# A change to a kernel

A Trainium2 kernel in raw Bass. Each change is traced through the code before it is run; then its result is given, and at the end why.

## The inputs

From the reference program:

~~~python
kernel_name = 'mk_perceiver_d2_seqx_r8_70aa50'
~~~

The reference program's inputs, by name, type and shape:

~~~text
x: float32 [2, 128, 256]
ctx_2048: float32 [2, 2048, 256]
L0_xattn_Wq: float32 [256, 2048]
L0_xattn_Wk: float32 [256, 2048]
L0_xattn_Wv: float32 [256, 2048]
L0_xattn_Wo: float32 [2048, 256]
L0_attn_W_in: float32 [256, 768]
L0_attn_b_in: float32 [768]
L0_attn_W_out: float32 [256, 256]
L0_attn_b_out: float32 [256]
L0_attn_gamma: float32 [256]
L0_attn_beta: float32 [256]
L0_ffn_gate_w: float32 [8, 256]
L0_ffn_expert_w: float32 [8, 256, 256]
L0_ffn_expert_b: float32 [8, 256]
L1_xattn_Wq: float32 [256, 256]
L1_xattn_bq: float32 [256]
L1_xattn_Wkv: float32 [256, 512]
L1_xattn_bkv: float32 [512]
L1_xattn_Wp: float32 [256, 256]
L1_xattn_bp: float32 [256]
L1_ffn_w_gate: float32 [1024, 256]
L1_ffn_w_up: float32 [1024, 256]
L1_ffn_w_down: float32 [256, 1024]
~~~

## The kernel

This version passes the check below. Parts that the changes do not touch are left out, as marked.

~~~python
from collections import defaultdict
from contextlib import ExitStack
from itertools import chain
import numpy as np
import concourse.bass as bass
from concourse import mybir
F32 = mybir.dt.float32
BF16 = mybir.dt.bfloat16
FP16 = mybir.dt.float16
FP8 = mybir.dt.float8e4
I32 = mybir.dt.int32
U32 = mybir.dt.uint32
# ... lines 13 to 15 left out
P = 128
B, S, D = 2, 128, 256
SKV = 2048
KD = D // P
# ... lines 20 to 26 left out
FF = 1024
NF = FF // P
SEG, DIL = 64, 2
MXB = 32
MX_SLICES = 8
MX_SLICE = 3 * D * FF // P // MX_SLICES
# ... lines 33 to 47 left out
LATE = 8
QUARTERS = 4
BLK = 512
NB = KT * P // BLK
CHUNK = 1024
NC = KT * P // CHUNK
HALF = 2048
NH = KT * P // HALF
NT = CHUNK // P
N_UP = 2.0 ** 24
AHEAD = NB + NB // 2
DRAIN = (0, 2, 2, 2, 3, 3, 2, 2, 1, 1, 1, 1)
SECONDS = ((1, 1), (1, 2), (2, 0), (2, 2))
BACK_DVE = 5
DG, DW = 4, 32
PAIRS = H1 // DIL
OWN = S // DIL
SETS = OWN + P + DIL + DG + DIL
SEMAPHORES = """
    x_in wqk_in0 wqk_in1 wvo_in0 wvo_in1 wvo_parts c_in0 c_in1 c_in2 c_in3 late_in0 late_in1 wkv_in bkv_in
    mx_in0 mx_in1 mix_in gate_in expert_in0 expert_in1 expert_in2 wq1_in ahead_in wp1_scaled out_written
    constants ln0 ln1 root0 root1
    xnT_mm xnT_out q_mm q_copied qk_mm qk_hi qk_lo c_hi_act c_hi_pool c_lo cT_mm cT_dve cT_act wkv_hi wkv_lo
    late_hi late_lo late_turned
    scores raw_max max exp e_hi e_lo hi_turned0 hi_turned1 lo_turned0 lo_turned1 pv inv_sum u_out u_hi u_lo u_turned0 u_turned1 uT uT_copied oT oT_out oT_lo
    head_out added
    kv k_biased v_biased v_abs k_steps k_rounded k_pool k_cut k_turned0 k_turned1 mx_steps mx_round mx_done mx_turned
    v_scale_pe v_scale_dve v_rounded_dve v_rounded_pool q_zeros
    mix_pe0 mix_act0 mix_dve0 mix_pool0 ex_pe0 ex_act0 ex_dve0 qu_pe0 qu_act0 qu_dve0
    mix_pe1 mix_act1 mix_dve1 mix_pool1 ex_pe1 ex_act1 ex_dve1 qu_pe1 qu_act1 qu_dve1
    at_pe0 at_act0 at_dve0 at_pool0 at_pe1 at_act1 at_dve1 at_pool1 q_first q_max q_steps q_bias q_second q_exp q_turned00 q_turned01 q_turned10 q_turned11 q_pv q_back q_back_dve q_back_act
    dil_pe0 dil_act0 dil_dve0 ff_pe0 ff_act0 ff_dve0 ff_mid0 ff_half00 ff_half10
    dil_pe1 dil_act1 dil_dve1 ff_pe1 ff_act1 ff_dve1 ff_mid1 ff_half01 ff_half11 ff_pool0 ff_pool1 ex_taken ex_added written
"""
def steps(text):
    return {name: n + 1 for n, name in enumerate(text.split())}
CONSTANTS = steps("zeros ones minus_half ident ident16 ident_fp16 iota iota_f")
V_SCALE_PE = steps("turned inverse")
V_SCALE_DVE = steps("top clamp over diag0 diag1 inverse")
MIX_PE = steps("xT q k v a yT out")
MIX_ACT = (steps("xT k_norm v_norm yT"), steps("xT q k v k_norm v_norm yT out"))
MIX_DVE = (steps("q k v y added"), steps("y"))
MIX_POOL = (steps("gamma beta plus_norm plus_bias turn0 turn1 cos rotated product norms root unit"),
            steps("gamma beta plus_norm plus_bias q k v turn0 turn1 cos rotated product norms root unit added"))
EX_PE = steps("xT gate prod0 prod1 prod2 prod3 prod4 prod5 prod6 prod7 coefT bias")
EX_ACT = steps("xT exp coefT")
EX_DVE = steps("logits best gap where where_f plus_one first second coef0 coef1 coef a0 a1 a2 a3 a4 a5 a6 a7 bias")
QU_PE = steps("xT q qT")
QU_ACT = steps("xT qT0 qT1 qT2 qT3")
QU_DVE = steps("biased amax clamp inverse over up both0 both1")
AT_PE = steps("yT0 out0 yT1 out1")
AT_ACT = steps("yT0 out0 yT1 out1")
AT_DVE = steps("total0 over_total0 over_sum0 total1 over_total1 over_sum1 added1")
AT_POOL = steps("bias added0 added1")
DIL_PE = steps("own xT nat s0 s1 t0 t1 pv")
DIL_ACT = steps("xT nat0 nat1 exp0 exp1 t0 t1")
DIL_DVE = steps("parity apart0 apart1 top0 less0 top1 less1 den inv share over added")
FF_PE = steps("aT g0 u0 g1 u1 g2 u2 g3 u3 mT0 mT1 out")
FF_ACT = (steps("aT tanh0 up0 tanh1 up1 tanh2 up2 tanh3 up3 mT0 mT1"), steps("aT gate0 gate1 gate2 gate3 mT0 mT1"))
FF_POOL = (steps("a_unit a_scaled a_power a_back mid0 mid1 unit0 scaled0 mid2 power0 back0 mid3 unit1 scaled1 power1 back1"),
           steps("unit0"))
MX = steps("amax power scale top bottom up expo units cut")
BLOCKS = (steps("amax clamp over power rounded"), steps("amax clamp over power scaled rounded back"))
BY_POOL = 2
WARM = 10
NORM = steps("cross mix mix_twice experts attend dilated feed")
# ... lines 114 to 121 left out
QU_WOVEN = "norm xT q both qT+copies"
# ... lines 123 to 126 left out
QU_AT = dict(norm=(29, 1), apply=(29, 3), xT=(30, 1), q=(30, 3), both=(31, 0), qT=(31, 2), copies=(31, 3))
# ... lines 128 to 134 left out
def flat(ap):
    names = "abcde"[:len(ap.shape) - 1]
    return ap if len(names) == 1 else ap.rearrange(f"p {' '.join(names)} -> p ({' '.join(names)})")
# ... lines 138 to 147 left out
class Side:
# ... lines 149 to 151 left out
    def upto(self, slot):
        while self.slot is not None and self.slot <= slot:
            self.slot = next(self.program, None)
    def rest(self):
        while self.slot is not None:
# ... lines 157 to 166 left out
class Tiles:
    def __init__(self, nc, stack):
        def sb(name, shape, dt=F32):
            return stack.enter_context(nc.sbuf_tensor(name, shape, dt))
        self.psum = stack.enter_context(nc.psum_tensor("psum", [P, 8 * 512], F32))
        self.ident = sb("ident", [P, P])
        self.ident16 = sb("ident16", [P, P], BF16)
        self.ident_fp16 = sb("ident_fp16", [P, P], FP16)
        self.ones = sb("ones", [P, P])
        self.minus_half = sb("minus_half", [P, 4])
# ... lines 177 to 184 left out
        upper = space[:, (KT // 2 + 1) * D:(KT + 1) * D].bitcast(FP16)
        self.qT = upper[:, 0:UNITS * P].rearrange("p (b a r c) -> p b a r c", b=B, r=KG, c=P)
        self.q_both = upper[:, UNITS * P:(UNITS + KG * B) * P].rearrange("p (b h t d) -> p b h t d", b=B, h=H1, t=2)
        self.v_int = space[:, 0:KT * D // 2].bitcast(FP16).rearrange("p (t d) -> p t d", d=D)
        self.v_abs = sb("v_abs", [P, D])
        self.v_scale = sb("v_scale", [P, KD])
        self.kT = sb("kT", [P, H1 // KG, KT * P], FP16)
        self.c_nat = sb("c_nat", [P, B, 2, KTB, D], FP16)
        self.cT = sb("cT", [P, B, 2, KTB, KD, P], FP16)
        self.y = flat(self.cT[:, 1]).rearrange("p (a k) -> p a k", a=2)
        first = flat(self.c_nat[:, 0])
# ... lines 196 to 208 left out
        self.iota_f = sb("iota_f", [P, E])
# ... lines 210 to 221 left out
        place, free = flat(self.cT[:, 0]), 0
        self.mix = {}
        for n, w in (("W_in", KD * 3 * D), ("W_out", KD * D), ("b_in", 3 * D), ("b_out", D), ("gamma", D),
                     ("beta", D), ("rot_cos", D // 2), ("rot_sin", D // 2), ("v_inv", D)):
            self.mix[n] = place[:, 2 * free:2 * (free + w)].bitcast(F32)
            free += w
        for n in ("W_in", "W_out"):
            self.mix[n] = self.mix[n].rearrange("p (k n) -> p k n", k=KD)
    def bank(self, n, m=1):
        return self.psum[:, n * 512:(n + m) * 512]
class CrossTiles:
    def __init__(self, nc, stack, m):
        def sb(name, shape, dt=F32):
            return stack.enter_context(nc.sbuf_tensor(name, shape, dt))
        self.e_all = sb("e_all", [P, SKV])
        self.e_hi = sb("e_hi", [P, SKV], FP16)
        self.e_lo = sb("e_lo", [P, SKV], FP16)
        self.eT = sb("eT", [P, 2, 2, KTB, P], FP16)
# ... lines 240 to 254 stand in the diff
        self.inv_sum = sb("inv_sum", [P, 1])
        self.wkv_land = flat(self.e_all)[:, 0:KD * 2 * D].rearrange("p (k n) -> p k n", k=KD)
        self.c_land = m.v_raw[:, KTB:KT, :]
        self.late_land = flat(m.cT[:, 1]).bitcast(F32).rearrange("p (t d) -> p t d", d=D)
class ContextTiles:
    def __init__(self, nc, stack):
        def sb(name, shape, dt=F32):
            return stack.enter_context(nc.sbuf_tensor(name, shape, dt))
        self.wkv = [sb(f"wkv{n}", [P, KD, 2 * D], FP16) for n in range(2)]
        self.bkv = sb("bkv", [P, 2 * D])
        self.k_tmp = sb("k_tmp", [P, D])
        self.k_amax = sb("k_amax", [P, H1])
        self.k_inv = sb("k_inv", [P, H1])
        self.k_int = sb("k_int", [P, 2, D], BF16)
        self.k_scale = sb("k_scale", [P, 2, H1])
        self.k_full = sb("k_full", [P, D])
        self.k_parts = sb("k_parts", [P, 2, H1, 2, HD1], FP16)
class SliceTiles:
# ... lines 273 to 282 stand in the diff
class MixTiles:
    def __init__(self, nc, stack, b, turned=None):
        def sb(name, shape, dt=F32):
            return stack.enter_context(nc.sbuf_tensor(f"{name}{b}", shape, dt))
        self.xm = sb("xm", [P, D])
        self.qkv = sb("qkv", [P, 3 * D])
        self.turned = (sb("turned", [P, D]) if turned is None else turned).rearrange("p (a n) -> p a n", a=2)
class AheadTiles:
    def __init__(self, nc, stack, m):
        def sb(name, shape, dt=F32):
            return stack.enter_context(nc.sbuf_tensor(name, shape, dt))
        self.expert_wT = sb("expert_wT", [P, KD, E * D])
        self.wp1 = sb("wp1", [P, KD, D])
        self.bp1 = sb("bp1", [P, D])
        self.sets = sb("sets", [P, SETS])
        self.mask = self.sets[:, 0:OWN]
# ... lines 299 to 302 left out
class AttentionTiles:
    def __init__(self, nc, stack, m):
        def sb(name, shape, dt=F32):
            return stack.enter_context(nc.sbuf_tensor(name, shape, dt))
# ... lines 307 to 309 left out
        self.yT = flat(m.c_nat[:, 1]).rearrange("p (a t q) -> p a t q", a=2, q=P)
class DilatedTiles:
    def __init__(self, nc, stack):
        def sb(name, shape, dt=F32):
            return stack.enter_context(nc.sbuf_tensor(name, shape, dt))
# ... lines 315 to 324 left out
class FeedTiles:
    def __init__(self, nc, stack, m):
        def sb(name, shape, dt=F32):
            return stack.enter_context(nc.sbuf_tensor(name, shape, dt))
        self.w_inT = m.mx_T[:, 0:2 * NF * KD, :].rearrange("p (i f k) c -> p i f k c", i=2, k=KD)
        self.w_outT = m.mx_T[:, 2 * NF * KD:, :].rearrange("p (n f) c -> p f n c", n=KD)
        self.tmp = sb("mx_tmp1", [P, FF])
# ... lines 332 to 341 left out
def dve_norm(dve, m, s, b, n, src, room=None):
# ... lines 343 to 346 left out
    if room is None or not room.shared:
        dve.wait_ge(sem, base + 2)
        dve.tensor_scalar(m.rstd[:, b:b + 1], m.moments[:, b, 1:2], EPS, None, ALU.add).then_inc(sem, 1)
def pool_norm(pool, m, s, b, n, room=None):
    base = NORM_STEPS * (n - 1)
    if room is not None and room.shared:
# ... lines 353 to 355 left out
    pool.tensor_tensor(m.rstd[:, b:b + 1], m.rstd[:, b:b + 1], m.minus_half[:, 0:1], ALU.pow).then_inc(
        s[f"root{b}"], 1)
def pool_normed(pool, m, s, b, n, room, src, dst):
    pool_norm(pool, m, s, b, n, room)
    if room.shared:
        pool.wait_ge(s[f"root{b}"], n)
        pool.tensor_scalar(dst, src, m.moments[:, b, 0:1], m.rstd[:, b:b + 1], ALU.subtract, ALU.mult).then_inc(
            s[f"ln{b}"], 1)
def dve_normed(dve, m, s, b, n, src, dst):
    dve.wait_ge(s[f"root{b}"], n)
    dve.tensor_scalar(dst, src, m.moments[:, b, 0:1], m.rstd[:, b:b + 1], ALU.subtract, ALU.mult).then_inc(
# ... lines 367 to 371 left out
def pe_idle_product(pe, m, ps):
    return pe.matmul(ps, m.ident_fp16[:, :], m.kT[:, 0, 0:BLK], start=True, stop=True)
# ... lines 374 to 377 left out
def pe_turn_batch(pe, m, src, ps):
    for k in range(KD):
        ins = pe.transpose(ps[:, k * P:(k + 1) * P], src[:, k * P:(k + 1) * P], m.ident[:, :])
# ... lines 381 to 383 left out
        ins = pe.matmul(ps, m.xnT[:, k, b * P:(b + 1) * P], w[:, k, :], start=k == 0, stop=k == KD - 1)
    return ins
def sp_load(sp, m, c, d, s, t):
# ... lines 387 to 394 left out
    sp.dma_start(m.x_res[:, :, :], t["x"].rearrange("b s d -> s b d")).then_inc(s["x_in"], 16)
# ... lines 396 to 401 left out
    sp.dma_start(c.wkv_land[:, :, :], t["L1_xattn_Wkv"].rearrange("(k p) n -> p k n", p=P)).then_inc(s["wkv_in"], 16)
    sp.dma_start(d.bkv[:, :], t["L1_xattn_bkv"].partition_broadcast(P)).then_inc(s["bkv_in"], 16)
# ... lines 404 to 414 left out
def sp_load_output(sp, c, s, t, u):
    h = u % H0
    if u < TURNED:
        values, out, sem = value_weights(c.wvo_h[:, u % 2, :]), c.wvo_h[:, u % 2, D:2 * D], s[f"wvo_in{u % 2}"]
# ... lines 419 to 422 left out
    sp.dma_start(out, t["L0_xattn_Wo"][h * HD0:(h + 1) * HD0, :]).then_inc(sem, 16)
def value_weights(both):
    return both[:, 0:D].rearrange("p (k n) -> p k n", k=KD)
def sp_cross(sp, m, c, d, g, s, t):
    for u in range(UNITS + 2):
        if u + 3 < UNITS:
            sp.wait_ge(s["qk_mm"], u + 2)
            sp_load_query(sp, c, s, t, u + 3)
        if 0 < u <= UNITS:
            v = u - 1
            if v > 1:
                sp.wait_ge(s["pv"], v - 1)
            sp.wait_ge(s["e_hi"], v + 1)
            sp.dma_start_transpose(c.eT[:, v % 2, 0], c.e_hi[:, :]).then_inc(s[f"hi_turned{v % 2}"], 16)
            sp.wait_ge(s["e_lo"], v + 1)
            sp.dma_start_transpose(c.eT[:, v % 2, 1], c.e_lo[:, :]).then_inc(s[f"lo_turned{v % 2}"], 16)
            sp_turn_values(sp, c, s, v - 2)
        if 4 <= u <= UNITS + 1:
            if u - 2 < TURNED:
                sp.wait_ge(s["wvo_parts"], 2 * (u - 3))
            else:
                sp.wait_ge(s["qk_mm"], UNITS)
            sp_load_output(sp, c, s, t, u - 2)
        if 0 < u <= H0:
            for kt in (2 * u - 2, 2 * u - 1):
                sp.wait_ge(s["k_cut"], kt + 1)
                sp.dma_start_transpose(m.kT[:, :, kt * P:(kt + 1) * P], flat(d.k_parts[:, kt % 2])).then_inc(
                    s[f"k_turned{kt % 2}"], 16)
        if 4 <= u < 4 + GROUPS:
            tiles = slice((u - 4) * GROUP, (u - 3) * GROUP)
            sp.wait_ge(s["late_hi"], 2)
            sp.wait_ge(s["late_lo"], 2)
            for part in range(2):
                sp.dma_start_transpose(m.cT[:, 1, part, tiles].rearrange("p t k s -> p (t k) s"),
                                       flat(m.c_nat[:, 1, part, tiles])).then_inc(s["late_turned"], 16)
        if u == H0:
            sp.wait_ge(s["k_turned0"], 16 * H0)
            sp.wait_ge(s["k_turned1"], 16 * H0)
            sp_load_slice(sp, g, s, t, 0)
            sp_load_slice(sp, g, s, t, 1)
        n, part = divmod(u - H0 - 1, 2)
        if part == 0 and 0 < n <= MX_SLICES:
            tiles = slice((n - 1) * MX_SLICE // P, n * MX_SLICE // P)
# ... lines 466 to 480 left out
        if u == H0 + 4:
            sp.wait_ge(s["v_scale_pe"], V_SCALE_PE["turned"])
# ... lines 483 to 493 left out
def sp_turn_values(sp, c, s, v):
    if 0 <= v < TURNED:
# ... lines 496 to 498 left out
        sp.dma_start_transpose(c.uT_parts[:, v % 2].rearrange("p a k q -> p (a k) q"), flat(c.u_parts)).then_inc(
            s[f"u_turned{v % 2}"], 16)
def sp_load_slice(sp, g, s, t, n):
    sp.dma_start(g.land[n % 2][:, :], t["mx_weights"][:, n * MX_SLICE:(n + 1) * MX_SLICE]).then_inc(
# ... lines 503 to 507 left out
def pool_constants(pool, m, c, s):
    pool.memset(m.ident[:, :], 0.0).then_inc(s["constants"], 1)
    pool.memset(m.ones[:, :], 1.0).then_inc(s["constants"], 1)
    pool.memset(m.minus_half[:, :], -0.5).then_inc(s["constants"], 1)
    pool.wait_ge(s["constants"], CONSTANTS["minus_half"])
    pool.affine_select(out=m.ident[:, :], in_=m.ident[:, :], compare_op=ALU.not_equal, fill=1.0,
                       base=0, pattern=[[-1, P]], channel_multiplier=1).then_inc(s["constants"], 1)
    pool.wait_ge(s["constants"], CONSTANTS["ident"])
    pool.tensor_copy(m.ident16[:, :], m.ident[:, :]).then_inc(s["constants"], 1)
    pool.tensor_copy(m.ident_fp16[:, :], m.ident[:, :]).then_inc(s["constants"], 1)
    pool.iota(m.iota_i[:, :], [[1, E]], base=0, channel_multiplier=0).then_inc(s["constants"], 1)
    for b in range(B):
        pool_norm(pool, m, s, b, NORM["cross"])
    pool.wait_ge(s["constants"], CONSTANTS["iota"])
    pool.tensor_copy(m.iota_f[:, :], m.iota_i[:, :]).then_inc(s["constants"], 1)
    for n in range(GROUPS):
        tiles = slice(n * GROUP, (n + 1) * GROUP)
        if n < BY_POOL:
            pool.wait_ge(s[f"c_in{n}"], 16)
            pool.tensor_copy(m.c_nat[:, 0, 0, tiles, :], c.c_land[:, tiles, :]).then_inc(s["c_hi_pool"], 1)
            pool.wait_ge(s["c_hi_pool"], n + 1)
        else:
            pool.wait_ge(s["c_hi_act"], n - BY_POOL + 1)
        pool.tensor_tensor(m.c_nat[:, 0, 1, tiles, :], c.c_land[:, tiles, :], m.c_nat[:, 0, 0, tiles, :],
                           ALU.subtract).then_inc(s["c_lo"], 1)
def pool_cross(pool, m, c, d, g, s, side):
    full = d.k_full.rearrange("p (h d) -> p h d", h=H1)
    for u in range(UNITS + 3):
        w = u - 3
        if 0 <= w < TURNED:
            pool.wait_ge(s["u_hi"], w + 1)
# ... lines 539 to 547 stand in the diff
            tiles = slice((u - 1) * LATE, u * LATE)
            pool.wait_ge(s["late_hi"], u)
            pool.tensor_tensor(m.c_nat[:, 1, 1, tiles, :], c.late_land[:, tiles, :], m.c_nat[:, 1, 0, tiles, :],
                               ALU.subtract).then_inc(s["late_lo"], 1)
        for kt in (2 * u, 2 * u + 1) if u < H0 else ():
            ints = d.k_int[:, kt % 2, :].rearrange("p (h d) -> p h d", h=H1)
            scale = spread(d.k_scale[:, kt % 2, :], 2, HD1)
            hi, lo = (d.k_parts[:, kt % 2, :, n, :] for n in range(2))
            pool.wait_ge(s["k_rounded"], kt + 1)
            if kt > 1:
                pool.wait_ge(s[f"k_turned{kt % 2}"], 16 * (kt // 2))
            if kt > 0:
                pool.wait_ge(s["k_cut"], kt)
            pool.tensor_tensor(full, ints, scale, ALU.mult).then_inc(s["k_pool"], 1)
            pool.tensor_tensor(hi, ints, scale, ALU.mult).then_inc(s["k_pool"], 1)
            pool.wait_ge(s["k_pool"], 2 * kt + 2)
            pool.tensor_tensor(lo, full, hi, ALU.subtract).then_inc(s["k_cut"], 1)
# ... lines 565 to 580 left out
        ins = pe.matmul(ps[:, 0:P], c.wq_h[:, at, k, :], m.xnT[:, k, b * P:(b + 1) * P], start=k == 0,
                        stop=k == KD - 1)
    ins.then_inc(s["q_mm"], 1)
def pe_fold_key(pe, m, c, s, u):
    ps = m.bank(4)
    pe.wait_ge(s["q_copied"], u + 1)
    for k in range(KD):
        ins = pe.matmul(ps[:, (k + 1) * P:(k + 2) * P], c.wk_h[:, u % 2, k * P:(k + 1) * P], c.qT[:, :],
                        start=True, stop=True)
    ins.then_inc(s["qk_mm"], 1)
def act_query(act, m, c, s, u):
# ... lines 592 to 594 left out
    act.mul(c.qT[:, :], m.bank(4)[:, 0:P], float(UP / np.sqrt(HD0))).then_inc(s["q_copied"], 1)
def act_fold_key(act, m, c, s, u):
# ... lines 597 to 599 left out
    act.copy(flat(c.qk[:, u % 2, 0]), m.bank(4)[:, P:3 * P]).then_inc(s["qk_hi"], 1)
def dve_fold_key(dve, m, c, s, u):
    dve.wait_ge(s["qk_hi"], u + 1)
    dve.tensor_tensor(flat(c.qk[:, u % 2, 1]), m.bank(4)[:, P:3 * P], flat(c.qk[:, u % 2, 0]),
                      ALU.subtract).then_inc(s["qk_lo"], 1)
def pe_setup(pe, m, c, s):
    pe.wait_ge(s["constants"], CONSTANTS["ones"])
    for _ in range(WARM):
        pe.matmul(m.bank(7)[:, 0:P], m.ones[:, :], m.ones[:, :], start=True, stop=True)
    pe.wait_ge(s["constants"], CONSTANTS["ident"])
# ... lines 610 to 629 left out
def pe_turn_context(pe, m, c, s, h):
# ... lines 631 to 634 left out
    for j in range(2):
        for k in range(KD):
            ins = pe.transpose(ps[:, (j * KD + k) * P:(j * KD + k + 1) * P],
                               c.c_land[:, 2 * h + j, k * P:(k + 1) * P], m.ident[:, :])
# ... lines 639 to 647 left out
def act_setup(act, m, c, d, s):
# ... lines 649 to 652 left out
    def turned(h):
        act.wait_ge(s["cT_mm"], h + 1)
        act.copy(flat(m.cT[:, 0, 0, 2 * h:2 * h + 2]), m.bank(5 + h % 3)).then_inc(s["cT_act"], 1)
    def split(n):
        tiles = slice(n * GROUP, (n + 1) * GROUP)
        act.wait_ge(s[f"c_in{n}"], 16)
        act.copy(m.c_nat[:, 0, 0, tiles, :], c.c_land[:, tiles, :]).then_inc(s["c_hi_act"], 1)
    latents(0, 0)
    turned(0)
    turned(1)
    act_query(act, m, c, s, 0)
    act_fold_key(act, m, c, s, 0)
    for h in range(2, 6):
        turned(h)
    act_query(act, m, c, s, 1)
    turned(6)
    turned(7)
    act_fold_key(act, m, c, s, 1)
    act.wait_ge(s["wkv_in"], 16)
# ... lines 672 to 675 left out
def dve_setup(dve, m, c, d, s):
    def turned(h):
        dve.wait_ge(s["cT_act"], h + 1)
        dve.tensor_tensor(flat(m.cT[:, 0, 1, 2 * h:2 * h + 2]), m.bank(5 + h % 3), flat(m.cT[:, 0, 0, 2 * h:2 * h + 2]),
                          ALU.subtract).then_inc(s["cT_dve"], 1)
    dve.wait_ge(s["x_in"], 16)
# ... lines 682 to 685 left out
    turned(0)
    turned(1)
    dve_fold_key(dve, m, c, s, 0)
    for h in range(2, 2 * GROUPS):
        turned(h)
    dve_fold_key(dve, m, c, s, 1)
    dve.wait_ge(s["wkv_hi"], 1)
    dve.scalar_tensor_tensor(d.wkv[1][:, :, :], c.wkv_land[:, :, :], UP, d.wkv[0][:, :, :],
                             ALU.mult, ALU.subtract).then_inc(s["wkv_lo"], 1)
# ... lines 695 to 702 left out
def turned_due(u):
    return u - 4 if 0 <= u - 4 < TURNED else None
def last_due(u):
    return u - 3 if TURNED <= u - 3 < UNITS else None
def pe_cross(pe, m, c, d, g, s, side):
    s_ps, kv_ps, o_ps, u_ps = m.bank(0, 4), m.bank(5), m.bank(6), m.bank(7)[:, 0:D]
# ... lines 709 to 721 left out
    def keys_values(kt):
# ... lines 723 to 728 left out
        for k in range(KD):
            for w_part, c_part in TERMS:
                ins = pe.matmul(kv_ps, m.cT[:, kt // KTB, c_part, kt % KTB, k, :], d.wkv[w_part][:, k, :],
                                start=(k, w_part, c_part) == (0, 0, 0), stop=(k, w_part, c_part) == (KD - 1, 1, 0))
# ... lines 733 to 743 left out
                ins = pe.matmul(u_ps, c.eT[:, v % 2, e_part, j, :], m.c_nat[:, v // H0, c_part, j, :],
                                start=(j, e_part, c_part) == (0, 0, 0), stop=(j, e_part) == (KTB - 1, 1))
        if q == 3:
            ins.then_inc(s["pv"], 1)
    def drain(u, q):
        for n in first_scores_due(u, q):
            pe_first(pe, m, s, n)
        if (n := second_scores_due(u, q)) is not None:
            pe_second(pe, m, s, 0, n)
    def turn_values(w):
        pe.wait_ge(s["u_out"], w + 1)
        pe.wait_ge(s["added"], w)
        for k in range(KD):
            ins = pe.transpose(o_ps[:, k * P:(k + 1) * P], c.u_sb[:, k * P:(k + 1) * P], m.ident[:, :])
        ins.then_inc(s["uT"], 1)
    def value_product(w):
        if w > 0:
            pe.wait_ge(s["added"], w)
        pe.wait_ge(s[f"u_turned{w % 2}"], 16 * (w // 2 + 1))
# ... lines 763 to 769 stand in the diff
    def output_product(w):
        pe.wait_ge(s["oT_out"], w + 1)
# ... lines 772 to 778 stand in the diff
        ins.then_inc(s["head_out"], 1)
    def last_value_product(w):
        pe.wait_ge(s["uT_copied"], w - TURNED + 1)
        pe.wait_ge(s["added"], w)
        pe.wait_ge(s[f"wqk_in{w % 2}"], 32 * (w // 2 + 2))
        for k in range(KD):
            ins = pe.matmul(o_ps[:, D:D + P], c.wq_h[:, w % 2, k, :], c.uT_sb[:, w % 2, k, :], start=k == 0,
                            stop=k == KD - 1)
        ins.then_inc(s["oT"], 1)
    def last_output_product(w):
        pe.wait_ge(s["oT_out"], w + 1)
        pe.matmul(o_ps[:, 0:D], c.oT_sb[:, :], c.wk_h[:, w % 2, :], start=True, stop=True).then_inc(s["head_out"], 1)
    for u in range(UNITS + 3):
        v = u - 2
        if 0 < u < UNITS:
            score(u)
# ... lines 795 to 799 left out
        if u == H0 + 1:
            pe.wait_ge(s["v_scale_dve"], V_SCALE_DVE["diag1"])
            pe.matmul(kv_ps[:, 0:D], m.ones[:, :], g.diagonals[:, :], start=True, stop=True).then_inc(
                s["v_scale_pe"], 1)
# ... lines 804 to 807 left out
        w, last = turned_due(u), last_due(u)
        if w is not None:
            value_product(w)
            if last is not None:
# ... lines 812 to 815 left out
        if last is not None:
# ... lines 817 to 824 left out
        if last is not None:
            last_value_product(last)
        elif w is not None:
# ... lines 828 to 832 left out
        if u == H0:
            pe.wait_ge(s["v_abs"], 2 * QUARTERS - 1)
            for k in range(KD):
                ins = pe.transpose(kv_ps[:, k * P:(k + 1) * P], m.v_abs[:, k * P:(k + 1) * P], m.ident[:, :])
            ins.then_inc(s["v_scale_pe"], 1)
        drain(u, 3)
        if last is not None:
            last_output_product(last)
def act_cross(act, m, c, s, side):
    s_ps, o_ps, u_ps = m.bank(0, 4), m.bank(6), m.bank(7)[:, 0:D]
    def turned_out(w):
        act.wait_ge(s["oT"], w + 1)
        if w > 0:
            act.wait_ge(s["head_out"], w)
        act.copy(c.oT_parts[:, 0, :] if w < HALVED else c.oT_sb[:, :], o_ps[:, D:D + P]).then_inc(s["oT_out"], 1)
    for u in range(UNITS + 3):
        v, w, last = u - 2, turned_due(u), last_due(u)
        if u in (1, 2):
# ... lines 851 to 861 stand in the diff
        side.upto(4 * u + 1)
        if w is not None:
            turned_out(w)
        if u < UNITS:
            act.wait_ge(s["max"], u + 1)
            if u > 0:
                act.wait_ge(s["e_lo"], u)
            else:
                act.wait_ge(s["wkv_lo"], 1)
            act.activation(c.e_all[:, :], s_ps, ACT.Exp, bias=c.neg_max[:, u % 2:u % 2 + 1], scale=1.0 / UP,
                           accum_out=c.row_sum[:, u:u + 1]).then_inc(s["exp"], 1)
            act.wait_ge(s["exp"], u + 1)
            if u > 0:
                act.wait_ge(s[f"hi_turned{(u - 1) % 2}"], 16 * ((u - 1) // 2 + 1))
            act.copy(c.e_hi[:, :], c.e_all[:, :]).then_inc(s["e_hi"], 1)
        side.upto(4 * u + 2)
# ... lines 878 to 883 left out
        if last is not None:
            act.wait_ge(s["uT"], last - TURNED + 1)
            act.wait_ge(s["oT"], last - 1)
            act.copy(flat(c.uT_sb[:, last % 2]), o_ps[:, 0:D]).then_inc(s["uT_copied"], 1)
# ... lines 888 to 890 left out
        if 0 <= v < UNITS:
# ... lines 892 to 898 left out
            if v < TURNED:
# ... lines 900 to 902 left out
                act.copy(c.u_parts[:, 0, :], c.u_sb[:, :]).then_inc(s["u_hi"], 1)
        side.upto(4 * u + 3)
    act_exponentials(act, m, s, 0, 3)
def dve_cross(dve, m, c, d, g, s, side):
    s_ps, kv_ps, o_ps = m.bank(0, 4), m.bank(5), m.bank(6)
# ... lines 908 to 910 left out
    def add_output(w):
        b = w // H0
        dve.wait_ge(s["head_out"], w + 1)
        dve.tensor_tensor(m.x_res[:, b, :], m.x_res[:, b, :], o_ps[:, 0:D], ALU.add).then_inc(s["added"], 1)
    def remainder(v):
# ... lines 916 to 918 left out
        dve.tensor_tensor(c.e_lo[:, :], c.e_all[:, :], c.e_hi[:, :], ALU.subtract).then_inc(s["e_lo"], 1)
    dve.wait_ge(s["bkv_in"], 16)
    for u in range(UNITS + 3):
        v, w, last = u - 2, turned_due(u), last_due(u)
# ... lines 923 to 937 left out
        if w is not None and w < HALVED:
            dve.wait_ge(s["oT_out"], w + 1)
            dve.tensor_tensor(c.oT_parts[:, 1, :], o_ps[:, D:D + P], c.oT_parts[:, 0, :], ALU.subtract).then_inc(
# ... lines 941 to 953 left out
        if w is not None and u != UNITS:
# ... lines 955 to 971 left out
        if last is not None:
# ... lines 973 to 1007 left out
def dve_slice_units(dve, g, s, n):
# ... lines 1009 to 1011 left out
    tmp = g.tmp.rearrange("p (n m) -> p n m", m=MXB)
# ... lines 1013 to 1025 left out
    dve.tensor_scalar(g.tmp[:, :].bitcast(I32), land[:, :].bitcast(I32), EXPONENT, None,
                      ALU.bitwise_and).then_inc(sem, 1)
    dve.wait_ge(sem, base + MX["expo"])
    dve.scalar_tensor_tensor(tmp, tmp, ROUND / 2.0, spread(am, 2, MXB), ALU.mult, ALU.max).then_inc(sem, 1)
def pool_slice_round(pool, g, s, n):
    land = g.land[n % 2][:, :]
    pool.wait_ge(s["mx_steps"], len(MX) * n + MX["units"])
    pool.tensor_tensor(land, land, g.tmp[:, :], ALU.add).then_inc(s["mx_round"], 1)
    pool.wait_ge(s["mx_round"], 2 * n + 1)
    pool.tensor_tensor(land, land, g.tmp[:, :], ALU.subtract).then_inc(s["mx_round"], 1)
# ... lines 1036 to 1044 left out
def dve_value_scales(dve, m, g, s, ps):
    top, sem = m.v_scale[:, :], s["v_scale_dve"]
    dve.wait_ge(s["v_scale_pe"], V_SCALE_PE["turned"])
# ... lines 1048 to 1051 left out
    dve.reciprocal(g.inverse[:, :], top).then_inc(sem, 1)
    dve.wait_ge(sem, V_SCALE_DVE["over"])
    for k in range(KD):
        dve.tensor_scalar(g.diagonals[:, k * P:(k + 1) * P], m.ident[:, :], g.inverse[:, k:k + 1], 1.0 / N_UP,
                          ALU.mult, ALU.mult).then_inc(sem, 1)
def dve_value_inverses(dve, m, s, ps):
    dve.wait_ge(s["v_scale_pe"], V_SCALE_PE["inverse"])
    dve.wait_ge(s["scores"], H0)
    dve.tensor_copy(m.mix["v_inv"], ps[:, 0:D]).then_inc(s["v_scale_dve"], 1)
def value_round(engine, m, s, n):
    read = (n - 1) // 2
    if n < 2:
        engine.wait_ge(s["v_scale_dve"], V_SCALE_DVE["inverse"])
    if n > 0:
        engine.wait_ge(s["v_rounded_dve"], read // 2 + 1)
    if read > 0:
        engine.wait_ge(s["v_rounded_pool"], (read + 1) // 2)
    tiles = slice(2 * n, 2 * n + 2)
    engine.tensor_tensor(m.v_int[:, tiles, :], m.v_raw[:, tiles, :], spread(m.mix["v_inv"], 1, 2), ALU.mult).then_inc(
        s["v_rounded_pool" if n % 2 else "v_rounded_dve"], 1)
# ... lines 1072 to 1110 left out
def pool_mix(pool, m, x, s, b, room, at):
# ... lines 1112 to 1135 left out
    turned = x.turned.rearrange("p a (n r) -> p a n r", r=2)
# ... lines 1137 to 1141 left out
    for r in range(2):
        pool.tensor_tensor(turned[:, :, :, r], pairs[:, :, :, 1 - r], spread(sin[:, :, r], 1, 2), ALU.mult).then_inc(
# ... lines 1144 to 1147 left out
    pool.tensor_tensor(kv_in, kv_in, x.turned[:, :, :], ALU.add).then_inc(sem, 1)
# ... lines 1149 to 1154 left out
    pool.tensor_tensor(m.inv_norm[:, :], m.inv_norm[:, :], m.minus_half[:, 0:1], ALU.pow).then_inc(sem, 1)
# ... lines 1156 to 1163 left out
def pe_mix(pe, m, x, s, b, room, at):
    sem, w = s[f"mix_pe{b}"], m.mix
    yield at["xT"]
    pe.wait_ge(s["v_scale_dve"], V_SCALE_DVE["inverse"])
# ... lines 1168 to 1185 left out
    pe.matmul(room[0][:, 0:D], m.ones[:, :], x.qkv[:, D:2 * D], start=True, stop=True).then_inc(sem, 1)
# ... lines 1187 to 1196 left out
def act_latents(act, m, b, ps):
    return act.copy(m.xnT[:, :, b * P:(b + 1) * P], ps[:, 0:D].rearrange("p (k s) -> p k s", k=KD))
def act_mix(act, m, x, s, b, room, at):
# ... lines 1200 to 1205 left out
    for n, name in enumerate("qkv" if room.shared else ""):
        yield at[f"qkv{n}"]
        act.wait_ge(s[f"mix_pe{b}"], MIX_PE[name])
        act.copy(x.qkv[:, n * D:(n + 1) * D], room[1 + n][:, 0:D]).then_inc(sem, 1)
    yield at["squares"]
    act.wait_ge(s[f"mix_pool{b}"], MIX_POOL[b]["rotated"])
    for n in range(2):
        if n > 0:
            act.wait_ge(sem, MIX_ACT[b]["k_norm"])
        act.activation(flat(x.turned), x.qkv[:, (n + 1) * D:(n + 2) * D], ACT.Square,
# ... lines 1216 to 1219 left out
    if room.shared:
        yield at["out"]
        act.wait_ge(s[f"mix_pe{b}"], MIX_PE["out"])
        act.copy(x.xm[:, :], room[2][:, 0:D]).then_inc(sem, 1)
def dve_experts(dve, m, s, b, room, at):
# ... lines 1225 to 1241 left out
    dve.tensor_tensor(m.second[:, :], m.best[:, 1:2], m.best[:, 0:1], ALU.subtract).then_inc(sem, 1)
# ... lines 1243 to 1253 left out
    dve.wait_ge(s["constants"], CONSTANTS["iota_f"])
    for j, share in enumerate((m.first, m.second)):
        dve.tensor_scalar(m.coef[:, j, :], m.iota_f[:, :], m.where_f[:, j:j + 1], share[:, :], ALU.is_equal,
# ... lines 1257 to 1272 left out
def pe_experts(pe, m, s, b, room, at, expert_wT=None):
# ... lines 1274 to 1308 left out
    pe.transpose(room[2 + len(rounds)][0:E, 0:P], m.coef[:, 0, :], m.ident[:, :]).then_inc(sem, 1)
# ... lines 1310 to 1316 left out
def act_experts(act, m, s, b, room, at, taken=None):
# ... lines 1318 to 1333 left out
    act.copy(m.coefT[:, :], room[2 + len(room.rounds(E))][0:E, 0:P]).then_inc(sem, 1)
    if room.shared:
# ... lines 1336 to 1338 left out
        act.copy(taken[:, E % 2, :], room[3 + E][:, 0:D]).then_inc(s["ex_taken"], 1)
def dve_queries(dve, m, s, b, room, at):
# ... lines 1341 to 1363 left out
    dve.wait_ge(sem, QU_DVE["inverse"])
# ... lines 1365 to 1367 left out
    dve.wait_ge(s["v_rounded_dve"], KT // 4)
    dve.wait_ge(s["v_rounded_pool"], KT // 4)
    for part in range(2):
        dve.tensor_scalar(m.q_both[:, b, :, part, :], heads, ROUND, -ROUND, ALU.add, ALU.add).then_inc(sem, 1)
def pe_queries(pe, m, s, b, room, at):
# ... lines 1373 to 1378 left out
    pe.wait_ge(s[f"qu_act{b}"], QU_ACT["xT"])
    pe.wait_ge(s["wq1_in"], 32)
    pe_times(pe, m, b, m.wq1, room[1][:, 0:D]).then_inc(sem, 1)
    yield from pe_leave(pe, room, at["q"], s[f"qu_dve{b}"], QU_DVE["biased"])
    yield at["qT"]
    pe.wait_ge(s[f"qu_dve{b}"], QU_DVE["both1"])
    q_all = flat(m.q_both[:, b])
    for g in range(H1 // KG):
        ins = pe.transpose(room[2].bitcast(FP16)[:, g * P:(g + 1) * P], q_all[:, g * P:(g + 1) * P],
                           m.ident_fp16[:, :])
    ins.then_inc(sem, 1)
    yield from pe_leave(pe, room, at["qT"], s[f"qu_act{b}"], QU_ACT["qT3"])
def act_queries(act, m, s, b, room, at):
    sem = s[f"qu_act{b}"]
    yield at["xT"]
    act.wait_ge(s[f"qu_pe{b}"], QU_PE["xT"])
    act_latents(act, m, b, room[0]).then_inc(sem, 1)
    yield at["copies"]
    act.wait_ge(s[f"qu_pe{b}"], QU_PE["qT"])
    act.wait_ge(s["q_zeros"], b + 1)
    for r in range(KG):
        rows = slice(r * DW, (r + 1) * DW)
        act.copy(m.qT[rows, b, :, r, :], room[2].bitcast(FP16)[rows, 0:H1 // KG * P].rearrange(
            "p (g c) -> p g c", c=P)).then_inc(sem, 1)
def pool_experts(pool, m, s, b, room, at, taken=None):
    x_b = m.x_res[:, b, :]
    yield at["norm"]
    pool_normed(pool, m, s, b, NORM["experts"], room, x_b, m.xn[:, b, :])
    for e in range(E + 1 if room.shared else 0):
        yield at[f"add{e}"]
        pool.wait_ge(s["ex_taken"], e + 1)
        if e > 0:
            pool.wait_ge(s["ex_added"], e)
        pool.tensor_tensor(x_b, x_b, taken[:, e % 2, :], ALU.add).then_inc(s["ex_added"], 1)
def pool_queries(pool, m, s, b, room, at):
    yield at["norm"]
    pool_normed(pool, m, s, b, NORM["attend"], room, m.x_res[:, b, :], m.xn[:, b, :])
    pool.wait_ge(s["v_rounded_dve"], KT // 4)
    pool.wait_ge(s["v_rounded_pool"], KT // 4)
    pool.memset(m.qT[:, b], 0.0).then_inc(s["q_zeros"], 1)
def pe_scores(pe, m, u, ps, at):
    b, group, r = u // H1, u % H1 // KG, u % KG
    return pe.matmul(ps, m.qT[:, b, group, r, :], m.kT[:, group, at:at + BLK], start=True, stop=True)
def pe_first(pe, m, s, n):
    if n == 0:
        pe.wait_ge(s["exp"], UNITS)
    if n % NB == 0 and n // NB % H1 < KG:
        pe.wait_ge(s[f"qu_act{n // (NB * H1)}"], QU_ACT[f"qT{n // NB % H1}"])
    if n > 2:
        pe.wait_ge(s["q_max"], n - 2)
    pe_scores(pe, m, n // NB, m.bank(n % 3), n % NB * BLK).then_inc(s["q_first"], 1)
def second_place(u, q):
    return 3 + 2 * (q % 2) if u > 0 else 3
def pe_second(pe, m, s, u, q):
    n = NC * u + q
    if u == 0 and q > 0:
        pe.wait_ge(s["q_exp"], q)
    elif n == NC:
        pe.wait_ge(s["q_exp"], NC)
# ... lines 1438 to 1442 left out
        ins = pe_scores(pe, m, u, m.bank(second_place(u, q) + k), q * CHUNK + k * BLK)
# ... lines 1444 to 1458 left out
def pe_attention(pe, m, x, s, side):
# ... lines 1460 to 1474 left out
    def turn(n):
# ... lines 1476 to 1481 left out
        for j in range(BLK // P):
            ins = pe.matmul(m.bank(back_bank(n))[:, j * P:(j + 1) * P], y[:, j * P:(j + 1) * P], m.ident_fp16[:, :],
# ... lines 1484 to 1489 left out
    pe.wait_ge(s["v_rounded_dve"], KT // 4)
    pe.wait_ge(s["v_rounded_pool"], KT // 4)
# ... lines 1492 to 1507 left out
def act_attention(act, m, x, s, side):
# ... lines 1509 to 1513 left out
    for n in range(BACK_DVE, NB):
        act.wait_ge(s["q_back"], n + 1)
        act.wait_ge(s["q_pv"], NH * (UNITS - 2))
        back(act.copy, x, m, n).then_inc(s["q_back_act"], 1)
def back_bank(n):
    return n % 3 if n < NB // 2 else n - 1
def back(copy, x, m, n):
    tiles = slice(n * BLK // P, (n + 1) * BLK // P)
    return copy(flat(x.yT[:, (UNITS - 1) % 2, tiles, :]), m.bank(back_bank(n)))
# ... lines 1523 to 1603 left out
def pe_output(pe, m, x, a, s, b, half, room, at):
# ... lines 1605 to 1610 left out
    pe.transpose(room[0][:, 0:P], x.att[:, b, cols], m.ident[:, :]).then_inc(sem, 1)
# ... lines 1612 to 1619 left out
def act_output(act, m, x, s, b, half, room, at):
    yield at[f"yT{half}"]
    act.wait_ge(s[f"at_pe{b}"], AT_PE[f"yT{half}"])
    act.copy(m.xnT[:, half, b * P:(b + 1) * P], room[0][:, 0:P]).then_inc(s[f"at_act{b}"], 1)
    if room.shared:
# ... lines 1625 to 1630 left out
        act.copy(x.taken[:, half, :], room[1][:, 0:D]).then_inc(s[f"at_act{b}"], 1)
def dve_dilated(dve, m, x, a, s, b, room, at):
# ... lines 1633 to 1644 left out
    for r in range(DIL):
        ins = dve.tensor_scalar(x.mine.rearrange("p (n r d) -> p n r d", r=DIL, d=HD1)[:, :, r, :],
                                x_b.rearrange("p (n r d) -> p n r d", r=DIL, d=HD1)[:, :, r, :],
                                m.moments[:, b, 0:1], x.parity[:, r:r + 1], ALU.subtract, ALU.mult)
# ... lines 1649 to 1673 left out
def dve_scores_less(dve, x, a, s, b, room, n):
# ... lines 1675 to 1680 left out
    dve.tensor_tensor(sc, scores, spread(top, 2, OWN), ALU.subtract).then_inc(sem, 1)
def pe_dilated(pe, m, x, a, s, b, room, at):
# ... lines 1683 to 1688 left out
        ins = pe.matmul(room[1][:, k * OWN:(k + 1) * OWN], x.mine[:, k * P:(k + 1) * P], a.pair[:, 0:OWN], start=True,
                        stop=True)
# ... lines 1691 to 1698 left out
    for n in range(KD):
        yield at[f"s{n}"]
        scores = room[3 + n][:, 0:DG * OWN]
        pe.matmul(scores.rearrange("p (a s) -> p a s", a=DG), m.ident[:, :], spread(a.mask, 1, DG), start=True,
# ... lines 1703 to 1705 left out
        pe.matmul(scores, x.mineT[:, n, :], flat(x.apart[:, n]), start=False, stop=True).then_inc(sem, 1)
        yield from pe_leave(pe, room, at[f"s{n}"], s[f"dil_dve{b}"], DIL_DVE[f"less{n}"])
    for n in range(KD):
# ... lines 1709 to 1711 left out
        for j in range(DIL):
            pairs = slice(n * DG + DIL * j, n * DG + DIL * (j + 1))
            ins = pe.transpose(room[5 + n][:, j * P:(j + 1) * P], flat(x.sc[:, pairs, :]), m.ident[:, :])
# ... lines 1715 to 1717 left out
    for n in range(PAIRS // 2):
        pe.wait_ge(s[f"dil_act{b}"], DIL_ACT["t1" if n >= PAIRS // 4 else "t0"])
        ins = pe.matmul(room[7][:, n * DIL * DW:(n + 1) * DIL * DW], x.scT[:, n, :], flat(x.nat[:, n]), start=True,
# ... lines 1721 to 1723 left out
def act_dilated(act, m, x, a, s, b, room, at):
# ... lines 1725 to 1727 left out
    act.copy(flat(x.mineT), room[0][:, 0:D]).then_inc(sem, 1)
# ... lines 1729 to 1733 left out
    for n in range(KD):
        yield at[f"exp{n}"]
        sc = flat(x.sc[:, n * DG:(n + 1) * DG, :])
        act.wait_ge(s[f"dil_dve{b}"], DIL_DVE[f"less{n}"])
        act.activation(sc, sc, ACT.Exp, scale=HD1 ** -0.5).then_inc(sem, 1)
    for n in range(KD):
        yield at[f"t{n}"]
        act.wait_ge(s[f"dil_pe{b}"], DIL_PE[f"t{n}"])
        act.copy(flat(x.scT[:, DIL * n:DIL * (n + 1), :]), room[5 + n][:, 0:D]).then_inc(sem, 1)
# ... lines 1743 to 1753 left out
def dve_block_scale(dve, sem, src, tmp, amax, power, over):
    blocks, scaled = (z.rearrange("p (n m) -> p n m", m=MXB) for z in (src, tmp))
# ... lines 1756 to 1758 left out
def dve_block_clip(dve, sem, tmp, low):
    largest = 7.5 * FP8_UNIT
    dve.tensor_scalar(low, tmp, largest, -largest, ALU.min, ALU.max, saturate=False).then_inc(sem, 1)
def dve_block_round(dve, sem, tmp, low, dst, power):
    whole, out = (z.rearrange("p (n m) -> p n m", m=MXB) for z in (low, dst))
    dve.wait_ge(sem, BLOCKS[1]["scaled"])
    dve_block_clip(dve, sem, tmp, low)
    dve.wait_ge(sem, BLOCKS[1]["rounded"])
    dve.scalar_tensor_tensor(out, whole, 0.25 / FP8_UNIT, spread(power, 2, MXB), ALU.mult, ALU.mult).then_inc(sem, 1)
def dve_feed(dve, m, x, s, b, room, at):
# ... lines 1769 to 1780 left out
    dve_block_scale(dve, s[f"ff_dve{b}"], n_b, x.tmp[:, 0:D], x.amax[:, 0:nb], x.power[:, 0:nb], x.over[:, 0:nb])
    yield at["round"]
    dve_block_round(dve, s[f"ff_dve{b}"], x.tmp[:, 0:D], x.low[:, 0:D], x.a_q[:, :], x.power[:, 0:nb])
# ... lines 1784 to 1791 left out
def dve_feed_woven(dve, m, x, s, b, room, at):
# ... lines 1793 to 1798 left out
    dve_block_clip(dve, s[f"ff_dve{b}"], x.tmp[:, 0:D], x.low[:, 0:D])
# ... lines 1800 to 1810 left out
def dve_woven_half(dve, x, s, b, h, at):
# ... lines 1812 to 1817 left out
    dve_block_clip(dve, sem, x.tmp[:, cols], x.low[:, cols])
def dve_feed_last(dve, x, s, b, room, at):
    for h in range(2):
# ... lines 1821 to 1830 left out
        else:
            dve_block_scale(dve, s[f"ff_half{h}{b}"], mid, x.tmp[:, cols], amax, power, over)
    dve_half_round(dve, x, s, b, 0)
def pool_feed_last(pool, x, s, b):
# ... lines 1835 to 1837 left out
    pool_times_blocks(pool, s[f"ff_pool{b}"], FF_POOL[b]["unit0"], x.over[:, blocks], FP8_UNIT * 2.0, x.unit[:, :],
                      x.mid[:, cols], x.tmp[:, cols]).then_inc(sem, 1)
# ... lines 1840 to 1844 left out
def pool_feed_woven(pool, m, x, s, b, at):
    sem, nb, count = s[f"ff_pool{b}"], D // MXB, FF_POOL[b]
    def middle(n):
# ... lines 1848 to 1850 left out
        pool.tensor_tensor(x.mid[:, cols], x.mid[:, cols], x.tmp[:, cols], ALU.mult).then_inc(sem, 1)
    def half(h):
        return half_of(h, FF), half_of(h, FF // MXB), s[f"ff_half{h}{b}"]
    def scale(h):
# ... lines 1855 to 1857 left out
        pool_times_blocks(pool, sem, count[f"unit{h}"], x.over[:, blocks], FP8_UNIT * 2.0, x.unit[:, :],
                          x.mid[:, cols], x.tmp[:, cols]).then_inc(sem, 1)
# ... lines 1860 to 1866 left out
    pool_times_blocks(pool, sem, count["a_unit"], x.over[:, 0:nb], FP8_UNIT * 2.0, x.unit[:, 0:nb], m.xn[:, b, :],
                      x.tmp[:, 0:D]).then_inc(sem, 1)
# ... lines 1869 to 1891 left out
def dve_half_round(dve, x, s, b, h):
    cols, blocks = half_of(h, FF), half_of(h, FF // MXB)
    dve_block_round(dve, s[f"ff_half{h}{b}"], x.tmp[:, cols], x.low[:, cols], x.mid_q[:, cols], x.power[:, blocks])
def pe_feed(pe, m, x, s, b, room, at):
# ... lines 1896 to 1910 left out
    for k in range(KD):
        ins = pe.transpose(room[0].bitcast(BF16)[:, k * P:(k + 1) * P], x.a_q[:, k * P:(k + 1) * P], m.ident16[:, :])
# ... lines 1913 to 1927 left out
    for h in range(2):
# ... lines 1929 to 1934 left out
        for f in range(NF // 2):
            at_f = (h * NF // 2 + f) * P
            ins = pe.transpose(room[last + h].bitcast(BF16)[:, f * P:(f + 1) * P], x.mid_q[:, at_f:at_f + P],
                               m.ident16[:, :])
# ... lines 1939 to 1945 left out
def act_feed(act, m, x, s, b, room, at):
# ... lines 1947 to 1949 left out
    act.copy(flat(x.aT), room[0].bitcast(BF16)[:, 0:D]).then_inc(sem, 1)
    for n, parts in enumerate(rounds):
# ... lines 1952 to 1954 left out
        if room.shared:
# ... lines 1956 to 1960 left out
            act.mul(x.tmp[:, n * D:(n + 1) * D], room[2 + 2 * n][:, 0:D], 0.5).then_inc(sem, 1)
        else:
            act.activation(mid, gate, ACT.Silu).then_inc(sem, len(parts))
    for h in range(2):
        yield at[f"mT{h}"]
        act.wait_ge(s[f"ff_pe{b}"], FF_PE[f"mT{h}"])
        act.copy(flat(x.midT[:, h * NF // 2:(h + 1) * NF // 2, :]),
# ... lines 1968 to 1978 left out
def perceiver(nc, t):
    pe, act, dve, pool, sp = nc.tensor, nc.scalar, nc.vector, nc.gpsimd, nc.sync
    with ExitStack() as stack:
# ... lines 1982 to 2010 left out
        with ExitStack() as local:
# ... lines 2012 to 2017 left out
            output = woven(OUT_WOVEN[0], queries["qT"] + 1) | woven(OUT_WOVEN[1], NC * (H1 + 1) + 1)
# ... lines 2019 to 2055 left out
def constants():
# ... lines 2057 to 2075 left out
def kernel(**inputs):
# ... lines 2077 to 2080 left out
    arrays |= {"in_" + n: a for n, a in constants().items()}
# ... lines 2082 to 2091 left out
~~~

## The check

Each version is built for the chip and then run in the instruction-level simulator with its race detector on. The run must end, and the outputs must be finite and agree with the reference within bounds. A version can fail by a data race, a semaphore race, a deadlock, NaN or inf, wrong values, a read of memory that it has not written, or a refusal by the build. The simulator fills memory that was never written with NaN and refuses most reads of bytes that still belong to an earlier tile.

## Change 1, to the kernel above

~~~diff
--- before.py
+++ after.py
@@ -240,15 +240,15 @@
         self.wq_h = sb("wq_h", [P, 2, KD, HD0])
         self.wk_h = sb("wk_h", [P, 2, D])
         self.wvo_h = sb("wvo_h", [P, 2, 2 * D])
-        self.wvo_parts = sb("wvo_parts", [P, 2, 2 * D], FP16)
+        self.wvo_parts = sb("wvo_parts", [P, 2, 2, 2 * D], FP16)
         self.qT = sb("qT", [P, P])
         self.qk = sb("qk", [P, 2, 2, KD, P], FP16)
         self.u_sb = sb("u_sb", [P, D])
         self.u_parts = sb("u_parts", [P, 2, D], FP16)
         self.uT_parts = sb("uT_parts", [P, 2, 2, KD, P], FP16)
         self.uT_sb = flat(self.qk).bitcast(F32).rearrange("p (a k q) -> p a k q", a=2, k=KD)
-        self.oT_sb = sb("oT_sb", [P, P])
         self.oT_parts = sb("oT_parts", [P, 2, P], FP16)
+        self.oT_sb = flat(self.oT_parts).bitcast(F32)
         self.v_top = sb("v_top", [P, D])
         self.neg_max = sb("neg_max", [P, 2])
         self.row_sum = sb("row_sum", [P, UNITS])
@@ -273,10 +273,10 @@
     def __init__(self, nc, stack):
         def sb(name, shape, dt=F32):
             return stack.enter_context(nc.sbuf_tensor(name, shape, dt))
-        self.inverse = sb("v_inverse", [P, KD])
-        self.diagonals = sb("v_diagonals", [P, D])
+        self.tmp = sb("mx_tmp", [P, MX_SLICE])
+        self.diagonals = self.tmp[:, 0:D]
+        self.inverse = self.tmp[:, D:D + KD]
         self.land = [sb(f"mx_land{n}", [P, MX_SLICE]) for n in range(2)]
-        self.tmp = sb("mx_tmp", [P, MX_SLICE])
         self.amax = sb("mx_amax", [P, MX_SLICE // MXB])
         self.lim = sb("mx_lim", [P, 2, MX_SLICE // MXB])
         self.mx_q = sb("mx_q", [P, MX_SLICE], BF16)
@@ -539,9 +539,9 @@
             if w > 0:
                 pool.wait_ge(s[f"u_turned{(w - 1) % 2}"], 16 * ((w - 1) // 2 + 1))
             pool.tensor_tensor(c.u_parts[:, 1, :], c.u_sb[:, :], c.u_parts[:, 0, :], ALU.subtract).then_inc(s["u_lo"], 1)
-        if (turned := turned_due(u)) is not None:
-            pool.wait_ge(s["wvo_parts"], 2 * turned + 1)
-            pool.tensor_tensor(c.wvo_parts[:, 1, :], c.wvo_h[:, turned % 2, :], c.wvo_parts[:, 0, :],
+        if (n := turned_due(u + 1)) is not None:
+            pool.wait_ge(s["wvo_parts"], 2 * n + 1)
+            pool.tensor_tensor(c.wvo_parts[:, n % 2, 1, :], c.wvo_h[:, n % 2, :], c.wvo_parts[:, n % 2, 0, :],
                                ALU.subtract).then_inc(s["wvo_parts"], 1)
         side.upto(4 * u + 1)
         if u in (1, 2):
@@ -763,7 +763,7 @@
         pe.wait_ge(s["wvo_parts"], 2 * w + 2)
         for k in range(KD):
             for w_part, u_part in TERMS:
-                ins = pe.matmul(o_ps[:, D:D + P], value_weights(c.wvo_parts[:, w_part, :])[:, k, :],
+                ins = pe.matmul(o_ps[:, D:D + P], value_weights(c.wvo_parts[:, w % 2, w_part, :])[:, k, :],
                                 c.uT_parts[:, w % 2, u_part, k, :], start=(k, w_part, u_part) == (0, 0, 0),
                                 stop=(k, w_part, u_part) == (KD - 1, 1, 0))
         ins.then_inc(s["oT"], 1)
@@ -772,7 +772,7 @@
         if w < HALVED:
             pe.wait_ge(s["oT_lo"], w + 1)
             for o_part, w_part in TERMS:
-                ins = pe.matmul(o_ps[:, 0:D], c.oT_parts[:, o_part, :], c.wvo_parts[:, w_part, D:2 * D],
+                ins = pe.matmul(o_ps[:, 0:D], c.oT_parts[:, o_part, :], c.wvo_parts[:, w % 2, w_part, D:2 * D],
                                 start=(o_part, w_part) == (0, 0), stop=(o_part, w_part) == (1, 0))
         else:
             ins = pe.matmul(o_ps[:, 0:D], c.oT_sb[:, :], c.wvo_h[:, w % 2, D:2 * D], start=True, stop=True)
@@ -851,11 +851,11 @@
             tiles = slice((u - 1) * LATE, u * LATE)
             act.wait_ge(s[f"late_in{u - 1}"], 16)
             act.copy(m.c_nat[:, 1, 0, tiles, :], c.late_land[:, tiles, :]).then_inc(s["late_hi"], 1)
-        if w is not None:
-            act.wait_ge(s[f"wvo_in{w % 2}"], 32 * (w // 2 + 1))
-            if w > 0:
-                act.wait_ge(s["head_out"], w)
-            act.copy(c.wvo_parts[:, 0, :], c.wvo_h[:, w % 2, :]).then_inc(s["wvo_parts"], 1)
+        if (n := turned_due(u + 1)) is not None:
+            act.wait_ge(s[f"wvo_in{n % 2}"], 32 * (n // 2 + 1))
+            if n > 1:
+                act.wait_ge(s["head_out"], n - 1)
+            act.copy(c.wvo_parts[:, n % 2, 0, :], c.wvo_h[:, n % 2, :]).then_inc(s["wvo_parts"], 1)
         side.upto(4 * u)
         if u + 2 < UNITS:
             act_query(act, m, c, s, u + 2)
~~~

### Trace

1. The hunks in order.
 - `CrossTiles`: `wvo_parts` gains a slot axis (`[P, 2, 2, 2 * D]`, FP16). `oT_sb` becomes an F32 view of `oT_parts`.
 - `SliceTiles`: `diagonals` and `inverse` become views of `g.tmp`.
 - `pool_cross`: the weight remainder runs for `turned_due(u + 1)`, in slot `n % 2`; semaphore `wvo_parts`.
 - `value_product` and `output_product`: weights are read from slot `w % 2`.
 - `act_cross`: the weight copy runs one iteration earlier, waits on `head_out` at `n - 1` instead of `w`, and increments `wvo_parts`.

2. Space and shapes. `wvo_parts` goes from 2048 to 4096 bytes per partition. `oT_sb` (512), `diagonals` (1024) and `inverse` (8) go. The net is about +504 bytes if both sets are live together. The total cannot be formed from the printed lines. `flat(self.oT_parts)` is 256 FP16 columns, so the F32 view has 128, which the copy of `o_ps[:, D:D + P]` needs. `MX_SLICE` is 3·256·1024/128/8 = 768, and the views end at column 258. `value_weights(c.wvo_parts[:, w % 2, w_part, :])` receives `[P, 512]` as before. The shapes hold.

3. Can the first `oT_sb` write overtake the readers of `oT_parts`? `turned_out(w)` waits for `head_out` at w. At w = HALVED that is the end of `output_product(HALVED - 1)`, which itself did `pe.wait_ge(s["oT_lo"], w + 1)`. Both the Vector read of part 0 and the PE reads of both parts precede the new write. This closes on the `head_out` wait. The copies for the last units, around line 888, are not printed.

4. Is `g.tmp` free when the diagonals live there? `dve_value_scales` writes it after `v_scale_pe` "turned" (end of PE iteration H0), and PE reads `g.diagonals` at `u == H0 + 1`. `dve_value_inverses` waits for that product. A slice write such as `dve.tensor_scalar(g.tmp[:, :].bitcast(I32), ...)` is safe only if queued after that wait. The order of these calls in `dve_cross` is in lines left out, so this stays undecided.

5. Data in the two weight slots. Slot 0 is written for n = 0, 2, 4. For n = 2 the copy waits `head_out >= 1`, so `output_product(0)` is done, and with it PE's slot-0 reads for unit 0. For n = 3 it waits `head_out >= 2`, freeing slot 1. For n = 0 and 1 nothing was there. The reuse distance is right for PE's reads.

6. Deadlock? At iteration u = n + 3 ScalarE waits for `wvo_in` of n. SP loads unit n at its own iteration n + 2, after `wvo_parts >= 2 * (n - 1)`, which concerns unit n − 2. It also needs `e_hi` and `e_lo` for unit n + 1, made from ScalarE's iteration n + 1. `head_out >= n - 1` comes from PE iteration n + 2, fed by `turned_out(n - 2)` of ScalarE iteration n + 2. All precede iteration n + 3, so no cycle shows.

7. Counting on `wvo_parts`. Two engines increment one semaphore: ScalarE's copy n is meant to give 2n + 1 and Pool's remainder n to give 2n + 2. The waits read it so: Pool `2 * n + 1`, PE `2 * w + 2`, SP `2 * (u - 3)`. For these values to mean what they say, ScalarE's increment n must follow Pool's increment n − 1. In the earlier code `act.wait_ge(s["head_out"], w)` gave that: `head_out` w means `output_product(w - 1)`, after `value_product(w - 1)`, which waited for 2(w − 1) + 2 = 2w.

8. Does the new wait still give it? `head_out >= n - 1` reaches only `value_product(n - 2)`, which waited for 2(n − 2) + 2 = 2n − 2: Pool's increment n − 2. Pool's increment n − 1 is not covered. First trips:
 - n = 0: ScalarE, u = 3, raises 0 to 1. Pool, u = 3, waits 1, subtracts, then increments.
 - n = 1: ScalarE, u = 4, waits `wvo_in1 >= 32`; `n > 1` is false, so there is no `head_out` wait. It increments.
 The second value, 2, can come from Pool's remainder 0 or from ScalarE's copy 1. PE's `value_product(0)` waits exactly for 2.

9. Does another printed chain order Pool's remainder n − 1 before ScalarE's copy n?
 - `wvo_in` n: SP issues load n after `wvo_parts >= 2 * (n - 1)`, Pool's n − 2. In the same SP iteration `sp_turn_values` handles unit n − 1, whose remainder `u_lo` is Pool's instruction just before the `wvo_parts` subtraction. A wait there would cover `u_lo` only, not the next instruction.
 - `turned_out` at ScalarE iteration n + 2 waits `oT >= n - 1`, so `value_product(n - 2)`; again Pool's n − 2. For n = 1 the call for unit 0 comes after the copy, behind `side.upto(4 * u)`.
 - `hi_turned` for unit n + 1: SP issues it in iteration n + 2. The preceding SP iteration waited `k_cut` for tiles 2n and 2n + 1, which Pool makes in iteration n, before remainder n − 1 (Pool iteration n + 2).
 - `max` and `e_lo` come from the Vector engine, whose key lines are left out. Key tiles alternate between two buffers, so reusing a buffer for tiles 2u and 2u + 1 needs Pool's tiles of iteration u − 1. For u = n + 2 that is Pool iteration n + 1, still before remainder n − 1.
 None closes it, short of an unprinted wait.

10. A middle trip, n = 6: ScalarE has raised the count to 11 with copy 5. Pool's remainder 5 should make 12. Copy 6 needs only `head_out >= 5` and its load, so it may make 12 first. PE's `value_product(5)` waits for 12 and could then read `wvo_parts[:, 1, 1, :]` before Pool writes it. SP's `2 * (u - 3)` = 12 at u = 9 has the same fault: load 7 could overwrite `wvo_h` slot 1 while Pool reads unit 5. The Trainium skill's overview page has engines run in parallel and synchronize only through semaphores, so being usually faster is no order.

11. Pool's own wait `2 * n + 1` follows Pool's earlier increments in its in-order stream and needs ScalarE's copy n as well, provided ScalarE is not a further copy ahead. ScalarE's copy n + 1 waits `head_out >= n`, so the PE wait that can be met early is the weak link. The new remainder is a plain SBUF tensor operation, legal on Pool.

12. Weighing. The `wvo_parts` count is ambiguous from unit 0 and at each later unit: PE's wait `2 * w + 2` can be met by ScalarE's copy w + 1 in place of Pool's remainder w. A data race on the slot's low part follows from that same missing order. The `g.tmp` overlay is a lesser, undecided risk that would come later, near H0 + 1. The forecast is a semaphore race on `wvo_parts`.

Verdict before the run: it fails with a semaphore race (chance of passing: 12 in 100).

### Result

The version failed with a semaphore race.

~~~text
SemaphoreRace: PE (I-604) waits for semaphore $105 wvo_parts >= 2, which can be met by Pool (I-5989) (incremented it to 2) and also by Pool (I-5989) (incremented it to 2), Activation (I-3807) (incremented it to 3), Pool (I-6008) (incremented it to 4): on hardware the wait may pass after either.
~~~

## Trying a fix

Steps 8 and 12 found this. The message's PE wait `wvo_parts >= 2` is `value_product(0)`; Pool I-5989 is remainder 0, Activation I-3807 copy 1, Pool I-6008 remainder 1. ScalarE's copy n needs an order after Pool's remainder n - 1, counted as `2 * n`.

~~~diff
--- before.py
+++ after.py
@@ -854,4 +854,6 @@
         if (n := turned_due(u + 1)) is not None:
             act.wait_ge(s[f"wvo_in{n % 2}"], 32 * (n // 2 + 1))
+            if n > 0:
+                act.wait_ge(s["wvo_parts"], 2 * n)
             if n > 1:
                 act.wait_ge(s["head_out"], n - 1)
~~~

Copy n now follows remainder n - 1, so the increments alternate and the waits of PE, Pool and SP each have one meaning. ScalarE's iteration n + 3 waits on Pool's iteration n + 2, whose `u_hi` comes from ScalarE's iteration n + 1, so no cycle shows. No space is added. The remaining risk is the `g.tmp` overlay of `diagonals` and `inverse`, whose order rests on left-out lines and which this race may have hidden. Chance of passing: 77 in 100.

The patched version passed the check.

The run confirms that one wait for `2 * n` closes the race on `wvo_parts`; it passed in the simulator and was not run on a chip. This is a cure, and the earlier copy and the second slot stay. It gives up the overlap of ScalarE's copy n with Pool's remainder n - 1, which lie in different slots. The `g.tmp` overlay passed along with it, but no run tested that hunk alone.

## Why change 1 failed

A wait for at least a count is sound when each increment it did not count is ordered after the wait, or after the increments that it counted. The race detector held PE's wait for 2 to this rule. Before the change `act.wait_ge(s["head_out"], w)` gave that order. A chip could be harmed: PE could read `wvo_parts[:, 0, 1, :]` before Pool writes it, since engines synchronize only through semaphores, as the Trainium skill's overview states.

The trace in hindsight. Steps 7 and 8 decided it, with the first trip at PE's wait for 2. Step 10's middle trip on PE is the same fault at another unit, which the message does not name.

Step 10's reload of `wvo_h` likely does not follow. In the same iteration, before load 7, SP calls `sp_turn_values` for unit 6, which reads the part of `u_parts` that Pool's `u_lo` 6 writes. It has to wait for that write, in lines left out, and Pool's in-order stream puts the write after remainder 5.

Step 11's proviso is not needed: Pool has made n increments itself when it waits for 2n + 1, so the other n + 1 are ScalarE's copies 0 to n, in order.

Step 12's "each later unit" goes too far. `turned_due` ends before `TURNED`, so the last turned unit has no copy w + 1, and its wait counts every increment.

Step 9 rested partly on left-out Vector lines, and the result bears out that no hidden chain ordered the first pair. Step 4's doubt about `g.tmp` also rested on left-out lines. The patched version keeps that overlay and passed, so the check found no fault in its order.

To carry over. When a wait is weakened or moved, recheck every semaphore that more than one engine raises: the new wait may still protect the reuse of a slot, while the old one was all that ordered the engines' increments. An increment that a wait did not count, and that could meet it in place of one that it counted, must come after that wait or after the increments that it counted.
